# A change to a kernel

A Trainium2 kernel in raw Bass. Each change is traced through the code before it is run; then its result is given, and at the end why.

## The inputs

The reference program's inputs, by name, type and shape:

~~~text
x: float32 [6250, 128]
src: int32 [206250]
dst: int32 [206250]
edge_attr_128: float32 [206250, 128]
edge_attr_4: float32 [206250, 4]
edge_attr_8: float32 [206250, 8]
L0_gnn_W_l: float32 [128, 128]
L0_gnn_b_l: float32 [128]
L0_gnn_W_r: float32 [128, 128]
L0_gnn_b_r: float32 [128]
L0_gnn_W_e: float32 [128, 128]
L0_gnn_att: float32 [8, 16]
L0_gnn_b_att: float32 [128]
L0_gnn_W1: float32 [128, 512]
L0_gnn_b1: float32 [512]
L0_gnn_W2: float32 [512, 128]
L0_gnn_b2: float32 [128]
L0_gnn_g1: float32 [128]
L0_gnn_be1: float32 [128]
L0_gnn_g2: float32 [128]
L0_gnn_be2: float32 [128]
L1_gnn_W1_0e: float32 [32, 64]
L1_gnn_W1_1o: float32 [32, 64]
L1_gnn_W_mlp1: float32 [8, 64]
L1_gnn_W_mlp2: float32 [64, 64]
L1_gnn_Wp_00: float32 [64, 32]
L1_gnn_Wp_01: float32 [64, 32]
L1_gnn_Wp_10: float32 [64, 32]
L1_gnn_Wp_11: float32 [64, 32]
L1_gnn_W2_0e: float32 [64, 32]
L1_gnn_W2_1o: float32 [64, 32]
~~~

## The kernel

This version passes the check below. Parts that the changes do not touch are left out, as marked.

~~~python
import numpy as np
from contextlib import ExitStack
import concourse.bass as bass
from concourse import mybir
F32 = mybir.dt.float32
BF16 = mybir.dt.bfloat16
I32 = mybir.dt.int32
ALU = mybir.AluOpType
ACT = mybir.ActivationFunctionType
P = 128
N, E, D, H = 6250, 206250, 128, 8
O = D // H
OX = O + 1
FF = 4 * D
FC = FF // P
MUL, RADIAL, HID = 32, 8, 64
V3 = 3 * MUL
TG = 4
GE = TG * P
G = -(-E // GE)
T = G * TG
E_PAD = G * GE
# ... lines 23 to 27 left out
BLOCKS = BATCHES * NB + 1
PARTS = 3
NARROW = P // PARTS
U = 8
PEEL = G % U + U
# ... lines 33 to 40 left out
class Step:
    def __init__(self, at, i=0, stride=U):
        self.at, self.i, self.stride = at, i, stride
    def back(self, n):
        return Step(self.at - n, self.i, self.stride)
    def index(self, scale=1, plus=0):
        base = self.at * scale + plus
        return base if isinstance(self.i, int) else self.i * (self.stride * scale) + base
    def uses(self, n=1, by=1):
        base = (self.at // n + 1) * by
        return base if isinstance(self.i, int) else self.i * (self.stride // n * by) + base
    def slot(self, n):
        return self.at % n
def at_least(eng, sem, value):
    if not isinstance(value, int) or value > 0:
        eng.wait_ge(sem, value)
def steps(eng, total, peel, unroll, tail, body, last=0):
    for k in range(peel):
        body(Step(k, 0, unroll), lambda lag, k=k: 0 <= k - lag < total)
    with eng.Fori(0, (total - last - peel) // unroll) as i:
        for u in range(unroll):
            body(Step(peel + u, i, unroll), lambda lag: True)
    for k in range(total - last, total + tail):
        body(Step(k, 0, unroll), lambda lag, k=k: 0 <= k - lag < total)
def by_width(eng, narrow, run):
    flag = eng.value_load(narrow[0:1, 0:1], min_val=0, max_val=1)
    with eng.If(flag > 0):
# ... lines 68 to 92 stand in the diff
class Ring:
# ... lines 94 to 109 stand in the diff
        for t in range(TG):
# ... lines 111 to 122 stand in the diff
    return [Step(g, 0, k.stride) for g, at in enumerate(MESSAGE_AT) if at + later == k.at]
def closing(k, lag, live):
    if not live(lag):
        return None
    s, j, n = place(k.back(lag))
    return (s, n, k.back(lag)) if j == n - 1 else None
def bc(ap, axis, n):
    ap = ap.unsqueeze(axis)
    shape = list(ap.shape)
    shape[axis] = n
    return ap.broadcast_to(shape)
def set_up(nc, sb, q, out, acc, ring):
    with ExitStack() as ctx:
        def tile(name, shape, dt=F32):
            return ctx.enter_context(nc.sbuf_tensor("set_" + name, shape, dt))
        used = []
        def sem(name):
            used.append(ctx.enter_context(nc.semaphore("set_" + name)))
            return used[-1]
        BN = NB * P
        CHUNKS = [0, 1, 4, 7, 10, BATCHES]
        SLOTS = 4
        rows = tile("rows", [P, SLOTS, NB, D])
        parts = tile("parts", [P, SLOTS, NB, PARTS, D], BF16)
        proj = ctx.enter_context(nc.psum_tensor("set_proj", [P, 8, BN], F32))
# ... lines 148 to 152 left out
        last_all, same = tile("last_all", [H, T], I32), tile("same", [H, 2, G + 1])
        span, widest = tile("span", [1, G]), tile("widest", [1, 1])
# ... lines 155 to 167 left out
        def in_each(name):
            return q[name].rearrange("(a n) -> a n", a=1).partition_broadcast(P).rearrange("p a n -> p (a n)")
        consts = [(dst_tiles[:, :], q["dst_tiles"]),
                  (base_all[:, :], q["dst_tiles"][0:1, :].partition_broadcast(P).rearrange("p a n -> p (a n)")),
                  (sb["tile_base"][:, :], q["dst_tiles"][0:1, :]),
                  (last_all[:, :], q["dst_tiles"][P - 1:P, :].partition_broadcast(H).rearrange("p a n -> p (a n)")),
# ... lines 174 to 177 left out
                  (sb["W_e"][:, :], q["L0_gnn_W_e"])]
# ... lines 179 to 186 left out
        with nc.Block() as block:
            @block.sync
            def _(sp):
                sp.dma_start(sb["W_l"][:, :], q["L0_gnn_W_l"]).then_inc(weights_loaded, 16)
                for c, loaded in enumerate(x_loaded):
                    cols = slice(CHUNKS[c] * BN, CHUNKS[c + 1] * BN)
                    sp.dma_start(sb["xT"][:, cols], q["xT"][:, cols]).then_inc(loaded, 16)
                    if c == 0:
                        sp.dma_start(sb["b_l"][:, :], in_each("L0_gnn_b_l")).then_inc(weights_loaded, 16)
                for n in range(BATCHES):
                    sp.wait_ge(rows_ready, n + 1)
                    sp.dma_start(nodes("xl", n), rows[:, n % SLOTS, :, :]).then_inc(xl_stored[n % SLOTS], 16)
# ... lines 199 to 201 left out
            def _(pe):
# ... lines 203 to 208 left out
                        last = nc.tensor.matmul(proj[:, n % 8, t * D:(t + 1) * D], sb["xT"][:, (n * NB + t) * P:(n * NB + t + 1) * P], sb["W_l"][:, :], start=True, stop=True)
                    last.then_inc(xl_projected, 1)
            @block.scalar
            def _(act):
# ... lines 213 to 216 left out
                for to, of in consts:
                    act.dma_start(to, of).then_inc(consts_loaded, 16)
            @block.gpsimd
            def _(pool):
                pool.memset(sb["ident"][:, :], 0.0).then_inc(masks, 1)
                pool.memset(sb["att_block"][:, :], 1.0).then_inc(masks, 1)
                pool.iota(p_i[:, :], pattern=[[0, 1]], base=0, channel_multiplier=1).then_inc(masks, 1)
                pool.iota(iota_i[:, :], pattern=[[1, P]], base=0, channel_multiplier=0).then_inc(masks, 1)
                pool.wait_ge(masks, 4)
                pool.affine_select(out=sb["ident"][:, :], in_=sb["ident"][:, :], compare_op=ALU.not_equal, fill=1.0,
                                   base=0, pattern=[[-1, P]], channel_multiplier=1).then_inc(masks, 1)
                pool.affine_select(out=sb["att_block"][:, :], in_=sb["att_block"][:, :], compare_op=ALU.is_ge, fill=0.0,
                                   base=0, pattern=[[-O, H]], channel_multiplier=1).then_inc(masks, 1)
                pool.wait_ge(masks, 6)
                pool.affine_select(out=sb["att_block"][:, :], in_=sb["att_block"][:, :], compare_op=ALU.is_ge, fill=0.0,
                                   base=O - 1, pattern=[[O, H]], channel_multiplier=-1).then_inc(masks, 1)
            @block.vector
            def _(dve):
# ... lines 235 to 242 left out
                dve.tensor_copy(sb["row"][:, :], p_i[:, :])
# ... lines 244 to 246 left out
                for n in range(BATCHES):
                    dve.wait_ge(xl_projected, n + 1)
                    at_least(dve, xl_stored[n % SLOTS], n // SLOTS * 16)
                    nc.vector.tensor_tensor(rows[:, n % SLOTS, :, :], proj[:, n % 8, :].rearrange("p (t f) -> p t f", f=D), bc(sb["b_l"][:, :], 1, NB), ALU.add).then_inc(rows_ready, 1)
                dve.tensor_tensor(limit_sb[:, :], lines[:, 1:], lines[:, 0:TL * P], ALU.is_equal).then_inc(chain, 1)
                dve.wait_ge(chain, 1)
                dve.tensor_scalar(limit_sb[:, :], limit_sb[:, :], 2 * BIG, -BIG, ALU.mult, ALU.add).then_inc(limits_ready, 1)
        with nc.Block() as block:
            @block.sync
            def _(sp):
# ... lines 257 to 260 left out
                sp.dma_start(q["limit"][0:E_PAD].rearrange("(p n) -> p n", p=LINES), limit_sb[:, :]).then_inc(limits_stored, 16)
                sp.dma_start(q["limit"][E_PAD:E_PAD + 1].rearrange("(a n) -> a n", a=1), last_limit[:, :]).then_inc(limits_stored, 16)
                for n in range(BATCHES):
                    sp.wait_ge(parts_ready, n + 1)
                    sp.dma_start(nodes("xr_parts", n), parts[:, n % SLOTS, :, :, :].rearrange("p t c f -> p t (c f)")).then_inc(parts_stored[n % SLOTS], 16)
                for to, of in later:
                    sp.dma_start(to, of).then_inc(ring.later_loaded, 16)
# ... lines 268 to 272 left out
            def _(pool):
# ... lines 274 to 276 left out
            def _(pe):
                pe.wait_ge(consts_loaded, 16 * len(consts))
                for n in range(BATCHES):
                    at_least(pe, parts_ready, n - 7)
                    nc.tensor.matmul(proj[:, n % 8, :], ones_row[:, :], b_r_row[:, :], start=True, stop=False)
                    for t in range(NB):
                        last = nc.tensor.matmul(proj[:, n % 8, t * D:(t + 1) * D], sb["xT"][:, (n * NB + t) * P:(n * NB + t + 1) * P], sb["W_r"][:, :], start=False, stop=t == NB - 1)
                    last.then_inc(xr_projected, 1)
            @block.scalar
            def _(act):
                for n in range(BATCHES + 1):
                    if n < BATCHES:
                        act.wait_ge(xr_projected, n + 1)
                        at_least(act, parts_stored[n % SLOTS], n // SLOTS * 16)
                        nc.scalar.activation(parts[:, n % SLOTS, :, 0, :], proj[:, n % 8, :].rearrange("p (t f) -> p t f", f=D), ACT.Copy).then_inc(high_ready, 1)
                    if n:
                        g = n - 1
                        act.wait_ge(rest_ready, g + 1)
                        nc.scalar.activation(parts[:, g % SLOTS, :, 1, :], proj[:, g % 8, :].rearrange("p (t f) -> p t f", f=D), ACT.Copy).then_inc(mid_ready, 1)
            @block.vector
            def _(dve):
# ... lines 298 to 312 left out
                dve.tensor_tensor(same[:, 0, 0:G], group_first, group_last, ALU.is_equal).then_inc(selects, 1)
                dve.tensor_tensor(same[:, 1, 1:G], group_first[:, 1:G], group_last[:, 0:G - 1], ALU.is_equal).then_inc(selects, 1)
# ... lines 315 to 320 left out
                dve.tensor_scalar(sb["narrow"][:, :], widest[:, :], float(NARROW), None, ALU.is_lt)
                dve.tensor_copy(sb["dst_pos"][:, :], dst_tiles[:, :])
                dve.tensor_copy(sb["first_pos"][:, :], group_first).then_inc(chain, 1)
                dve.tensor_scalar(sb["pass_on"][:, :], base_all[:, :], sb["row"][:, :], None, ALU.is_gt).then_inc(chain, 1)
                dve.tensor_tensor(sb["csel"][:, :], same[:, 0, 0:G], same[:, 1, 0:G], ALU.mult).then_inc(selects, 1)
                short = [(0, FIRST)] + [(sum(SIZES[:n]), sum(SIZES[:n + 1])) for n in range(len(SIZES) - len(LAST), len(SIZES))]
                for lo, hi in short:
                    dve.tensor_tensor(sb["dsel"][:, lo:hi][:, ::-1], same[:, 0, lo:hi], same[:, 1, lo + 1:hi + 1], ALU.mult).then_inc(selects, 1)
                def by_block(ap):
                    return ap.rearrange("p (s j) -> p s j", j=B)
                dve.tensor_tensor(by_block(sb["dsel"][:, FIRST:SHORT])[:, :, ::-1], by_block(same[:, 0, FIRST:SHORT]), by_block(same[:, 1, FIRST + 1:SHORT + 1]), ALU.mult).then_inc(selects, 1)
                dve.wait_ge(chain, 6)
                dve.tensor_scalar(sb["keep"][:, :], base_all[:, :], sb["row"][:, :], None, ALU.is_le)
                dve.tensor_scalar(sb["att_block"][:, :], sb["att_block"][:, :], att_col[:, :], None, ALU.mult)
                dve.wait_ge(selects, 5 + len(short))
                dve.tensor_scalar(sb["csel"][:, :], sb["csel"][:, :], 2 * BIG, -BIG, ALU.mult, ALU.add)
                dve.tensor_scalar(sb["dsel"][:, :], sb["dsel"][:, :], 2 * BIG, -BIG, ALU.mult, ALU.add)
        return used
def attention(nc, sb, q, out, acc, ring):
    with ExitStack() as ctx:
        def tile(name, shape, dt=F32):
            return ctx.enter_context(nc.sbuf_tensor("attn_" + name, shape, dt))
        def bank(name, shape):
            return ctx.enter_context(nc.psum_tensor("attn_" + name, shape, F32))
# ... lines 345 to 364 stand in the diff
        ends = tile("ends", [ROWS, 2, B])
        picked = tile("picked", [ROWS, 2, B])
        carry = tile("carry", [ROWS, 2])
        left = tile("left", [H, 2, B + 1])
# ... lines 369 to 381 stand in the diff
        pre_ready, fifth_ready, leaky_ready, logit_ready = sem("pre_ready"), sem("fifth_ready"), sem("leaky_ready"), sem("logit_ready")
        far_ready, exp_ready, factor_ready, msg_ready = sem("far_ready"), sem("exp_ready"), sem("factor_ready"), sem("msg_ready")
        sums_ready, factored, acc_steps = sem("sums_ready"), sem("factored"), sem("acc_steps")
# ... lines 385 to 393 stand in the diff
        @block.sync
        def _(sp):
            def run(wins):
                rows = NARROW * PARTS if wins == 1 else P
                rel_line = q["rel_group"] if wins == 1 else q["rel_tile"]
                def body(k, live):
# ... lines 400 to 424 stand in the diff
            by_width(sp, sb["narrow"], run)
            sp.wait_ge(ring.later_loaded, 16 * LATER)
        @block.gpsimd
        def _(pool):
            def body(k, live):
                if not live(0) or (isinstance(k.i, int) and k.at < EARLY):
                    return
                if not isinstance(k.i, int) or k.at >= NX:
                    pool.wait_ge(msg_ready, k.back(NX).uses())
                    pool.sem_inc(ring.pool_turn, 1)
                ring.gather(pool, k)
            steps(pool, G, PEEL, U, 0, body, sum(LAST))
        @block.tensor
        def _(pe):
            ident = sb["ident"]
# ... lines 440 to 473 stand in the diff
                                                    is_transpose=True, start=False, stop=t == TG - 1)
                        last.then_inc(pre_ready, 1)
                    for g in messages(k, 1, live):
                        pe.wait_ge(msg_ready, g.uses())
                        pe.wait_ge(onehot_ready, g.uses())
# ... lines 479 to 497 stand in the diff
                steps(pe, G, PEEL, U, TAIL, body, sum(LAST))
            by_width(pe, sb["narrow"], run)
# ... lines 500 to 525 stand in the diff
            ident = sb["ident"]
            dve.memset(att_pad[:, :], 0.0).then_inc(zeroed, 1)
            nc.vector.reduce_sum(head_of[:, :], ident[0:ROWS, 0:ROWS].rearrange("p (j h) -> p h j", h=H), mybir.AxisListType.X).then_inc(zeroed, 1)
            nc.vector.reduce_sum(group_of[:, :], ident[0:ROWS, 0:ROWS].rearrange("p (j h) -> p j h", h=H), mybir.AxisListType.X).then_inc(zeroed, 1)
            dve.tensor_copy(heads_of[:, :].rearrange("p (j h) -> p j h", h=H), bc(ident[0:H, 0:H], 1, B)).then_inc(zeroed, 1)
            dve.memset(right[:, :], -BIG).then_inc(zeroed, 1)
            dve.wait_ge(zeroed, 1)
            dve.tensor_copy(att_pad[:, ROWS - H:ROWS], sb["att_block"][:, :]).then_inc(zeroed, 1)
            dve.memset(left[:, 1, :], -BIG).then_inc(zeroed, 1)
            dve.wait_ge(zeroed, 7)
            def run(wins):
# ... lines 537 to 545 stand in the diff
                        block_of = [dve.value_load(sb["tile_block"][0:1, bass.ds(n.index(TG, w), 1)], min_val=0, max_val=BLOCKS - 2) for w in range(wins)]
                        at_least(dve, acc_steps, first)
                        if j == 0:
                            old = acc[:, bass.ds(block_of[0], 1), :, :].rearrange("p b h o -> p (b h) o")
                            nc.vector.tensor_tensor(old, old, bc(turn_ps[:, s.slot(2), FACTORS:FACTORS + H], 2, OX), ALU.mult).then_inc(factored, 1)
                            dve.wait_ge(factored, s.uses())
                        dve.wait_ge(sums_ready, n.uses())
                        for w in range(wins):
                            if w:
                                dve.wait_ge(acc_steps, first + 2 * w)
                            for part in range(2):
                                to = acc[:, bass.ds(block_of[w] + part, 1), :, :].rearrange("p b h o -> p (b h o)")
# ... lines 558 to 565 stand in the diff
                        dve.wait_ge(max_steps, s.index(MS, M_DROP))
# ... lines 567 to 574 stand in the diff
                        nc.vector.tensor_tensor(picked[0:R, :, 0:n], chain, bc(group_of[0:R, 0:n], 1, 2), ALU.mult).then_inc(max_steps, 1)
                        dve.wait_ge(max_steps, s.index(MS, M_PICKED))
                        nc.vector.reduce_sum(carry[0:R, :], picked[0:R, :, 0:n], mybir.AxisListType.X).then_inc(max_steps, 1)
                        dve.wait_ge(max_steps, s.index(MS, M_CARRY))
                        nc.vector.tensor_tensor_scan(turn_ps[0:R, b, :], limit[0:R, b, 0:GE], logit_ps[0:R, b, :],
                                                     carry[0:R, 0:1], ALU.min, ALU.max).then_inc(max_steps, 1)
# ... lines 581 to 588 stand in the diff
                        at_ends = turn_ps[0:H, b, ENDS:ENDS + 2 * B].rearrange("p (a j) -> p a j", a=2)[:, :, 0:n]
                        nc.vector.tensor_copy(left[:, b, B - n:B - n + 1], before).then_inc(max_steps, 1)
                        nc.vector.tensor_tensor_scan(left[:, b, B - n + 1:B + 1], sb["csel"][:, bass.ds(first.index(), n)], at_ends[:, 1, :],
# ... lines 592 to 601 stand in the diff
                                                     -BIG, ALU.min, ALU.max).then_inc(max_steps, 1)
                        dve.wait_ge(max_steps, s.index(MS, M_PREFIX))
                        at_least(dve, max_turns, s.index(MT))
                        nc.vector.tensor_tensor_scan(top[0:R, ::-1], limit[0:R, b, GE:0:-1], turn_ps[0:R, b, ::-1],
                                                     -BIG, ALU.min, ALU.max).then_inc(max_steps, 1)
                        dve.wait_ge(max_steps, s.index(MS, M_LOCAL))
                        nc.vector.tensor_tensor(ends[0:R, :, 0:n], bc(group_of[0:R, 0:n], 1, 2), bc(top[0:R, 0:GE:GE - 1], 2, n), ALU.mult).then_inc(max_steps, 1)
                    for g in messages(k, 0, live):
# ... lines 610 to 626 stand in the diff
    with ExitStack() as ctx:
        def tile(name, shape, dt=F32):
            return ctx.enter_context(nc.sbuf_tensor("upd_" + name, shape, dt))
        def bank(name, shape):
            return ctx.enter_context(nc.psum_tensor("upd_" + name, shape, F32))
        def sem(name):
            return ctx.enter_context(nc.semaphore("upd_" + name))
        BN = NB * P
        x_rows = tile("x_rows", [P, 4, NB, D])
        x_bias = tile("x_bias", [P, 2, NB, D])
        h_bias = tile("h_bias", [P, 2, NB, D])
        shift = tile("shift", [P, D])
        y = tile("y", [P, NB, D])
# ... lines 640 to 658 left out
        resid = sb["xT"][:, :].rearrange("p (t f) -> p t f", f=D)
# ... lines 660 to 675 left out
        block = ctx.enter_context(nc.Block())
        def nodes(table, k):
            return q[table][bass.ds(k.index(BN), BN), :].rearrange("(t p) f -> p t f", p=P)
        @block.sync
        def _(sp):
# ... lines 681 to 688 left out
            for one in done_with:
                sp.sem_clear(one)
            steps(sp, BATCHES, PN, UN, LAGS, body)
            for b in range(2):
                sp.wait_ge(feat_stored[b], Step(BATCHES - 2 + (BATCHES - b) % 2).uses(2, 16))
        @block.gpsimd
        def _(pool):
# ... lines 696 to 700 left out
            def body(k, live):
# ... lines 702 to 705 left out
                if live(1):
# ... lines 707 to 709 left out
                    to = h_bias[:, g.slot(2), :, :]
                    nc.gpsimd.tensor_tensor(to, h[:, g.slot(2), :, :], bc(node_row("g1"), 1, NB), ALU.mult).then_inc(h_scaled, 1)
                    pool.wait_ge(h_scaled, g.uses())
                    nc.gpsimd.tensor_tensor(to, to, bc(shift[:, :], 1, NB), ALU.add).then_inc(h_bias_ready, 1)
                if live(0):
                    rows = x_rows[:, k.slot(4), :, :]
                    pool.wait_ge(x_loaded[k.slot(4)], k.uses(4, 16))
                    at_least(pool, h_ready, k.back(2).uses())
                    nc.gpsimd.tensor_tensor(x_bias[:, k.slot(2), :, :], rows, bc(node_row("b_att"), 1, NB), ALU.add).then_inc(x_bias_ready, 1)
                    pool.wait_ge(x_bias_ready, k.uses())
                    nc.gpsimd.tensor_tensor(rows, rows, bc(node_row("be2"), 1, NB), ALU.add).then_inc(x_be2_ready, 1)
# ... lines 721 to 724 left out
        def _(pe):
# ... lines 726 to 760 left out
        def _(act):
            def body(k, live):
                if live(1):
                    g = k.back(1)
                    at_least(act, ffn_ready, g.back(1).uses())
                    for c in range(FC):
                        act.wait_ge(hidden_ready, g.index(FC, c + 1))
                        nc.scalar.activation(hidden[:, c, :], hidden_ps[:, c % 2, :], ACT.Gelu, bias=sb["b1"][:, c:c + 1]).then_inc(gelu_ready, 1)
                if live(3):
# ... lines 770 to 772 left out
                    nc.scalar.activation(x2T[:, :], x2T_ps[:, :], ACT.Copy).then_inc(x2T_ready, 1)
                if live(0):
                    act.wait_ge(h_turned, k.uses())
                    at_least(act, hidden_ready, k.index(FC))
                    nc.scalar.activation(hT[:, :], hT_ps[:, :], ACT.Identity, scale=sb["norm_columns"][:, 0:1], bias=sb["norm_columns"][:, 1:2]).then_inc(hT_ready, 1)
                if live(3):
# ... lines 779 to 781 left out
                    nc.scalar.activation(feat[:, g.slot(2), :, :], table_ps[:, :, 0:D], ACT.Copy, scale=FEAT_SCALE).then_inc(feat_ready, 1)
            steps(act, BATCHES, PN, UN, LAGS, body)
        @block.vector
        def _(dve):
# ... lines 786 to 798 left out
            def aggregate(chain, norm):
                chain.wait()
                dve.sem_inc(aggregate_turn, 1)
# ... lines 802 to 879 left out
def convolution(nc, sb, q, out, acc):
    with ExitStack() as ctx:
        def tile(name, shape, dt=F32):
            return ctx.enter_context(nc.sbuf_tensor("conv_" + name, shape, dt))
        def bank(name, shape):
            return ctx.enter_context(nc.psum_tensor("conv_" + name, shape, F32))
        def sem(name):
            return ctx.enter_context(nc.semaphore("conv_" + name))
        NX = 8
        ND = 4
        HE = GE // 2
        DX = 2 * D
        idx = [tile(f"idx{b}", [P, TG], I32) for b in range(ND)]
        rows = tile("rows", [P, NX, TG, D])
        radial = tile("radial", [2 * RADIAL, ND, HE])
        edge4 = tile("edge4", [P, T, 4])
        onehot = tile("onehot", [P, 2, TG, P])
# ... lines 897 to 911 left out
        onehot_ready, hid1_ready, gelu1_ready, hid2_ready, gelu2_ready = sem("onehot_ready"), sem("hid1_ready"), sem("gelu1_ready"), sem("hid2_ready"), sem("gelu2_ready")
        w_ready, scaled_ready, products, vals_ready = sem("w_ready"), sem("scaled_ready"), sem("products"), sem("vals_ready")
        sums_ready, acc_steps = sem("sums_ready"), sem("acc_steps")
# ... lines 915 to 918 left out
        def _(sp):
# ... lines 920 to 932 left out
        def _(pool):
# ... lines 934 to 948 left out
        def _(pe):
            def run(wins):
                def body(k, live):
                    if live(4):
# ... lines 953 to 956 left out
                        for t in range(TG):
                            to = sums_ps[:, g.slot(2), 0:DX] if wins == 1 else sums_ps[:, t // 2, t % 2 * DX:(t % 2 + 1) * DX]
# ... lines 959 to 979 left out
        def _(act):
            act.wait_ge(edge4_loaded, 16)
            def body(k, live):
                if live(2):
# ... lines 984 to 986 left out
                    for t in range(TG):
                        nc.scalar.activation(scaled[:, g.slot(2), t, :], w_ps[:, g.slot(2), t, 0:2 * MUL], ACT.Copy,
                                             scale=edge4[:, bass.ds(g.index(TG, t), 1), 0:1].rearrange("p t c -> p (t c)")).then_inc(scaled_ready, 1)
# ... lines 990 to 1000 left out
        def _(dve):
# ... lines 1002 to 1004 left out
            def run(wins):
                def body(k, live):
# ... lines 1007 to 1012 left out
                    if live(5):
                        g = k.back(5)
                        first = g.index(2 * wins)
                        for w in range(wins):
                            at = dve.value_load(sb["tile_block"][0:1, bass.ds(g.index(TG, w), 1)], min_val=0, max_val=BLOCKS - 2)
# ... lines 1018 to 1027 left out
                    if live(3):
# ... lines 1029 to 1034 left out
                        to, w = vals[:, s, :, :], w_ps[:, s, :, :]
# ... lines 1036 to 1051 left out
def finish_nodes(nc, sb, q, out, acc):
    with ExitStack() as ctx:
        def tile(name, shape, dt=F32):
            return ctx.enter_context(nc.sbuf_tensor("fin_" + name, shape, dt))
        def bank(name, shape):
            return ctx.enter_context(nc.psum_tensor("fin_" + name, shape, F32))
        def sem(name):
            return ctx.enter_context(nc.semaphore("fin_" + name))
        FULL = N // (NB * P)
# ... lines 1061 to 1080 left out
        def _(pe):
# ... lines 1082 to 1098 left out
        def _(act):
# ... lines 1100 to 1107 left out
        def _(pool):
# ... lines 1109 to 1115 left out
        def _(dve):
# ... lines 1117 to 1146 left out
        def _(sp):
# ... lines 1148 to 1155 left out
            for t in range(NB):
                n = min(P, REST - t * P)
                if n > 0:
                    lo = FULL * NB * P + t * P
# ... lines 1160 to 1164 left out
def program(nc, q, out):
    with ExitStack() as ctx:
        def tile(name, shape, dt=F32):
            return ctx.enter_context(nc.sbuf_tensor(name, shape, dt))
        sb = {}
# ... lines 1170 to 1179 left out
        with nc.sbuf_tensor("c_acc_attn", [P, BLOCKS, H, OX], F32) as acc:
# ... lines 1181 to 1185 left out
        with nc.sbuf_tensor("c_acc_conv", [P, BLOCKS, 2 * D], F32) as acc:
            convolution(nc, sb, q, out, acc)
            finish_nodes(nc, sb, q, out, acc)
def conv_weights(w):
# ... lines 1190 to 1201 left out
    for c in range(3):
        lo = MUL * (c + 1)
# ... lines 1204 to 1240 left out
    for name, shape in (("xr_parts", (N_PAD, PARTS * D)), ("rel_group", (E_PAD,)), ("rel_tile", (E_PAD,))):
# ... lines 1242 to 1245 left out
~~~

## The check

Each version is built for the chip and then run in the instruction-level simulator with its race detector on. The run must end, and the outputs must be finite and agree with the reference within bounds. A version can fail by a data race, a semaphore race, a deadlock, NaN or inf, wrong values, a read of memory that it has not written, or a refusal by the build. The simulator fills memory that was never written with NaN and refuses most reads of bytes that still belong to an earlier tile.

## Change 1, to the kernel above

~~~diff
--- before.py
+++ after.py
@@ -68,25 +68,25 @@
         run(1)
     with eng.Else():
         run(TG)
-B = 12
-SPAN = 2 * B
+B = 8
+RING = 3 * B
+SPAN = 2 * RING
 FIRST = G % B if G % B else B
-LAST = [8, 4]
-SIZES = [FIRST] + [B] * ((G - FIRST) // B - 1) + LAST
+LAST = [B, B]
+SIZES = [FIRST] + [B] * ((G - FIRST) // B - len(LAST)) + LAST
 WHERE = [(s, j) for s, n in enumerate(SIZES) for j in range(n)]
-STEADY = B + 7
+STEADY = B + 11
 SHORT = G - sum(LAST)
 def message_steps():
     at = []
     for g, (s, j) in enumerate(WHERE):
-        soonest = g - j + SIZES[s] - 1 + 8
+        soonest = g - j + SIZES[s] - 1 + 12
         if g + STEADY < SHORT:
             at.append(g + STEADY)
         else:
             at.append(max(soonest, SHORT, at[-1] + (at[-2] == at[-1])))
     return at
 MESSAGE_AT = message_steps()
-SAME_SLOT = [sum(SIZES[s % 2:s + 1:2]) for s in range(len(SIZES))]
 ROWS = H * B
 EARLY = 7
 LATER = 11
@@ -94,16 +94,16 @@
     def __init__(self, nc, ctx, q):
         self.q = q
         self.idx = ctx.enter_context(nc.sbuf_tensor("ring_idx", [P, 2, B * TG], I32))
-        self.rows = ctx.enter_context(nc.sbuf_tensor("ring_rows", [P, SPAN, TG, D], F32))
+        self.rows = ctx.enter_context(nc.sbuf_tensor("ring_rows", [P, RING, TG, D], F32))
         self.idx_loaded = [ctx.enter_context(nc.semaphore(f"ring_idx_loaded{b}")) for b in range(2)]
-        self.gathered = [ctx.enter_context(nc.semaphore(f"ring_gathered{b}")) for b in range(SPAN)]
+        self.gathered = [ctx.enter_context(nc.semaphore(f"ring_gathered{b}")) for b in range(RING)]
         self.pool_turn = ctx.enter_context(nc.semaphore("ring_pool_turn"))
         self.later_loaded = ctx.enter_context(nc.semaphore("ring_later_loaded"))
     def load(self, eng, s, first, n):
         eng.dma_start(self.idx[:, s.slot(2), 0:n * TG], self.q["src_tiles"][:, bass.ds(first.index(TG), n * TG)]).then_inc(self.idx_loaded[s.slot(2)], 16)
     def gather(self, pool, k):
         s, j, _ = place(k)
-        b = k.slot(SPAN)
+        b = k.slot(RING)
         if j == 0:
             pool.wait_ge(self.idx_loaded[s.slot(2)], s.uses(2, 16))
             pool.sem_inc(self.pool_turn, 1)
@@ -111,12 +111,11 @@
             pool.indirect_dma_start(self.rows[:, b, t, :], None, self.q["xl"][:, :],
                                     bass.IndirectOffsetOnAxis(ap=self.idx[:, s.slot(2), j * TG + t:j * TG + t + 1], axis=0)
                                     ).then_inc(self.gathered[b], 16)
+def every(k, n):
+    return Step(k.at // n, k.i, k.stride // n)
 def place(g):
     s, j = WHERE[g.at]
     return Step(s, g.i, SPAN // B), j, SIZES[s]
-def lines_in_slot(s):
-    base = 16 * SAME_SLOT[s.at]
-    return base if isinstance(s.i, int) else s.i * (16 * B) + base
 def messages(k, later, live):
     if not isinstance(k.i, int):
         return [k.back(STEADY + later)]
@@ -345,20 +344,23 @@
         def sem(name):
             return ctx.enter_context(nc.semaphore("attn_" + name))
         U = SPAN
-        NX = U
+        NX = RING
         ND = 4
+        NP = 3
+        NM = 3
+        NL = 4
         HX = H * OX
         ENDS, CHAIN, DROPS, FACTORS = TG * ROWS, TG * ROWS + 2 * B, TG * ROWS + 4 * B, TG * ROWS + 4 * B + H
         idx, xl_rows, idx_loaded, rows_gathered = ring.idx, ring.rows, ring.idx_loaded, ring.gathered
-        attrT = sb["xT"][:, 0:ND * GE].rearrange("p (b e) -> p b e", b=ND)
-        xr_win = tile("xr_win", [P, ND, TG, PARTS, D], BF16)
-        rel = tile("rel", [P, ND, GE], BF16)
+        attrT = sb["xT"][:, 0:2 * NP * GE].rearrange("p (b e) -> p b e", b=NP)
+        xr_win = sb["xT"][:, 2 * NP * GE:2 * NP * GE + ND * TG * PARTS * D // 2].bitcast(BF16).rearrange("p (b t c f) -> p b t c f", b=ND, t=TG, c=PARTS)
+        rel = tile("rel", [P, NP, 2 * GE], BF16)
         limit = tile("limit", [ROWS, 2, GE + 1])
-        onehot = tile("onehot", [P, 2, TG, P])
+        onehot = tile("onehot", [P, NM, TG, P])
         far = tile("far", [P, TG, P])
-        onehotT = tile("onehotT", [P, 2, GE], BF16)
+        onehotT = tile("onehotT", [P, NL, GE], BF16)
         fifth = tile("fifth", [P, 2, GE])
-        leaky = tile("leaky", [P, 2, GE])
+        leaky = tile("leaky", [P, NL, GE])
         att_pad = tile("att_pad", [P, 2 * ROWS - H])
         top = tile("top", [ROWS, GE])
         head_of, group_of, heads_of = tile("head_of", [ROWS, H]), tile("group_of", [ROWS, B]), tile("heads_of", [H, ROWS])
@@ -369,13 +371,13 @@
         right = tile("right", [H, B + 1])
         drop = tile("drop", [H, 1])
         drop_row = tile("drop_row", [H, P])
-        msg = tile("msg", [P, 2, TG, H, OX])
+        msg = tile("msg", [P, NM, TG, H, OX])
         pre_ps = bank("pre_ps", [P, 2, GE])
         logit_ps = bank("logit_ps", [P, 2, GE])
         turn_ps = bank("turn_ps", [P, 2, GE])
         sums_ps = bank("sums_ps", [P, 2, GE])
-        attr_xr_loaded = [sem(f"attr_xr_loaded{b}") for b in range(ND)]
-        rel_loaded = [sem(f"rel_loaded{b}") for b in range(ND)]
+        pair_loaded = [sem(f"pair_loaded{b}") for b in range(NP)]
+        xr_loaded = [sem(f"xr_loaded{b}") for b in range(ND)]
         limit_loaded = [sem(f"limit_loaded{b}") for b in range(2)]
         zeroed = sem("zeroed")
         onehot_ready, onehotT_ready = sem("onehot_ready"), sem("onehotT_ready")
@@ -385,9 +387,11 @@
         max_steps = sem("max_steps")
         M_PREFIX, M_LOCAL, M_ENDS, M_LEFT0, M_LEFT, M_RIGHT, M_PICKED, M_CARRY, M_CARRIED, M_TOP, M_DROP, M_SHIFT, M_ROW = range(1, 14)
         MS = 13
+        pe_turn = sem("pe_turn")
         max_turns = sem("max_turns")
         T_ENDS, T_CHAIN, T_EXP = 1, 2, 3
         MT = 3
+        LOGITS, LOCAL, ENDINGS, CHAINED, CHAIN_TURN, CARRIED, SHIFTED, TURNED = 4, 5, 6, 7, 8, 9, 10, 11
         TAIL = MESSAGE_AT[-1] + 2 - (G - 1)
         PEEL = FIRST + U
         block = ctx.enter_context(nc.Block())
@@ -400,25 +404,29 @@
                     if not live(0):
                         return
                     b = k.slot(ND)
-                    at_least(sp, pre_ready, k.back(ND).uses())
-                    sp.dma_start(rel[0:rows, b, :], rel_line[bass.ds(k.index(GE), GE)].rearrange("(a n) -> a n", a=1)
-                                 .partition_broadcast(rows).rearrange("p a n -> p (a n)")).then_inc(rel_loaded[b], 16)
-                    sp.dma_start(attrT[:, b, :], q["attrT"][:, bass.ds(k.index(GE), GE)]).then_inc(attr_xr_loaded[b], 16)
+                    if k.at % 2 == 0:
+                        pair, n = every(k, 2), min(2, G - k.at) if isinstance(k.i, int) else 2
+                        at_least(sp, pre_ready, k.back(2 * NP - 1).uses())
+                        sp.dma_start(rel[0:rows, pair.slot(NP), 0:n * GE], rel_line[bass.ds(k.index(GE), n * GE)].rearrange("(a n) -> a n", a=1)
+                                     .partition_broadcast(rows).rearrange("p a n -> p (a n)")).then_inc(pair_loaded[pair.slot(NP)], 16)
+                        sp.dma_start(attrT[:, pair.slot(NP), 0:n * GE], q["attrT"][:, bass.ds(k.index(GE), n * GE)]).then_inc(pair_loaded[pair.slot(NP)], 16)
                     for w in range(wins):
                         base = sp.value_load(sb["tile_base"][0:1, bass.ds(k.index(TG, w), 1)], min_val=0, max_val=N)
+                        if w == 0:
+                            at_least(sp, pre_ready, k.back(ND).uses())
                         if wins == 1:
-                            sp.dma_start(xr_win[0:rows, b, 0, 0, :], q["xr_parts"][bass.ds(base, NARROW), :].rearrange("n (c f) -> (n c) f", c=PARTS)).then_inc(attr_xr_loaded[b], 16)
+                            sp.dma_start(xr_win[0:rows, b, 0, 0, :], q["xr_parts"][bass.ds(base, NARROW), :].rearrange("n (c f) -> (n c) f", c=PARTS)).then_inc(xr_loaded[b], 16)
                         else:
-                            sp.dma_start(xr_win[:, b, w, :, :], q["xr_parts"][bass.ds(base, rows), :].rearrange("n (c f) -> n c f", c=PARTS)).then_inc(attr_xr_loaded[b], 16)
+                            sp.dma_start(xr_win[:, b, w, :, :], q["xr_parts"][bass.ds(base, rows), :].rearrange("n (c f) -> n c f", c=PARTS)).then_inc(xr_loaded[b], 16)
                     s, j, n = place(k)
-                    if j == 0:
-                        at_least(sp, max_steps, s.back(1).index(MS))
-                    if j == n // 2 and 0 < s.at < len(SIZES) - 1:
+                    if j == 2 and 0 < s.at < len(SIZES) - 1:
                         last = k.back(j + 1)
                         sp.wait_ge(rows_gathered[last.slot(NX)], last.uses(NX, 16 * TG))
                         ring.load(sp, s.back(-1), k.back(j - n), SIZES[s.at + 1])
-                    sp.dma_start(limit[j * H:(j + 1) * H, s.slot(2), :], q["limit"][bass.ds(k.index(GE), GE + 1)].rearrange("(a n) -> a n", a=1)
-                                 .partition_broadcast(H).rearrange("p a n -> p (a n)")).then_inc(limit_loaded[s.slot(2)], 16)
+                    if j == n - 2:
+                        first = q["limit"][bass.ds(k.back(j).index(GE), n * GE)]
+                        at_least(sp, max_steps, s.back(1).index(MS))
+                        sp.dma_start(limit[0:n * H, s.slot(2), :], bass.AP(first.tensor, first.offset, [[GE, n], [0, H], [1, GE + 1]])).then_inc(limit_loaded[s.slot(2)], 16)
                 steps(sp, G, PEEL, U, 0, body, sum(LAST))
                 for b in range(2):
                     sp.wait_ge(idx_loaded[b], 16 * len(range(b, len(SIZES), 2)))
@@ -440,34 +448,37 @@
             pe.wait_ge(zeroed, 6)
             def run(wins):
                 def body(k, live):
-                    if live(3):
-                        g = k.back(3)
+                    if live(LOGITS):
+                        g = k.back(LOGITS)
                         s, j, n = place(g)
                         pe.wait_ge(leaky_ready, g.uses())
                         if j == 0:
                             at_least(pe, max_steps, s.back(1).index(MS))
                         lo = (B - 1 - j) * H
-                        nc.tensor.matmul(logit_ps[0:n * H, s.slot(2), :], att_pad[:, lo:lo + n * H], leaky[:, g.slot(2), :], start=j == 0, stop=j == n - 1).then_inc(logit_ready, 1)
-                    if closing(k, 5, live):
-                        s, n, _ = closing(k, 5, live)
+                        nc.tensor.matmul(logit_ps[0:n * H, s.slot(2), :], att_pad[:, lo:lo + n * H], leaky[:, g.slot(NL), :], start=j == 0, stop=j == n - 1).then_inc(logit_ready, 1)
+                    if closing(k, ENDINGS, live):
+                        s, n, _ = closing(k, ENDINGS, live)
                         pe.wait_ge(max_steps, s.index(MS, M_ENDS))
+                        pe.sem_inc(pe_turn, 1)
                         nc.tensor.matmul(turn_ps[0:H, s.slot(2), ENDS:ENDS + 2 * B].rearrange("p (a j) -> p a j", a=2)[:, :, 0:n],
                                          head_of[0:n * H, :], ends[0:n * H, :, 0:n], start=True, stop=True).then_inc(max_turns, 1)
                     if live(1):
                         g = k.back(1)
                         b = g.slot(ND)
-                        pe.wait_ge(attr_xr_loaded[b], g.uses(ND, 16 * (1 + wins)))
+                        pair, o = every(g, 2), g.at % 2 * GE
+                        pe.wait_ge(pair_loaded[pair.slot(NP)], pair.uses(NP, 32))
                         at_least(pe, leaky_ready, g.back(2).uses())
-                        nc.tensor.matmul(pre_ps[:, g.slot(2), :], sb["W_e"][:, :], attrT[:, b, :], start=True, stop=False)
+                        nc.tensor.matmul(pre_ps[:, g.slot(2), :], sb["W_e"][:, :], attrT[:, pair.slot(NP), o:o + GE], start=True, stop=False)
+                        pe.wait_ge(xr_loaded[b], g.uses(ND, 16 * wins))
                         pe.wait_ge(onehotT_ready, g.uses())
                         if wins == 1:
                             rows = NARROW * PARTS
-                            nc.tensor.matmul(pre_ps[:, g.slot(2), :], xr_win[0:rows, b, 0, 0, :], onehotT[0:rows, g.slot(2), :], start=False, stop=False)
+                            nc.tensor.matmul(pre_ps[:, g.slot(2), :], xr_win[0:rows, b, 0, 0, :], onehotT[0:rows, g.slot(NL), :], start=False, stop=False)
                         else:
                             for t in range(TG):
                                 cols = slice(t * P, (t + 1) * P)
                                 for c in range(PARTS):
-                                    nc.tensor.matmul(pre_ps[:, g.slot(2), cols], xr_win[:, b, t, c, :], onehotT[:, g.slot(2), cols], start=False, stop=False)
+                                    nc.tensor.matmul(pre_ps[:, g.slot(2), cols], xr_win[:, b, t, c, :], onehotT[:, g.slot(NL), cols], start=False, stop=False)
                         pe.wait_ge(rows_gathered[g.slot(NX)], g.uses(NX, 16 * TG))
                         for t in range(TG):
                             last = nc.tensor.matmul(pre_ps[:, g.slot(2), t * P:(t + 1) * P], xl_rows[:, g.slot(NX), t, :], ident[:, :],
@@ -479,19 +490,20 @@
                         at_least(pe, acc_steps, g.back(2 if wins == 1 else 1).uses(1, 2 * wins))
                         for t in range(TG):
                             to = sums_ps[:, g.slot(2), 0:HX] if wins == 1 else sums_ps[:, t // 2, t % 2 * 256:t % 2 * 256 + HX]
-                            last = nc.tensor.matmul(to, onehot[:, g.slot(2), t, :], msg[:, g.slot(2), t, :, :].rearrange("p h o -> p (h o)"),
+                            last = nc.tensor.matmul(to, onehot[:, g.slot(NM), t, :], msg[:, g.slot(NM), t, :, :].rearrange("p h o -> p (h o)"),
                                                     start=wins > 1 or t == 0, stop=wins > 1 or t == TG - 1)
                         last.then_inc(sums_ready, 1)
-                    if closing(k, 5, live):
-                        s, n, _ = closing(k, 5, live)
+                    if closing(k, CHAIN_TURN, live):
+                        s, n, _ = closing(k, CHAIN_TURN, live)
                         pe.wait_ge(max_steps, s.index(MS, M_RIGHT))
                         to = turn_ps[0:n * H, s.slot(2), CHAIN:CHAIN + 2 * B].rearrange("p (a j) -> p a j", a=2)
                         nc.tensor.matmul(to[:, 0, 0:n], heads_of[:, 0:n * H], left[:, s.slot(2), B - n:B], start=True, stop=True)
                         nc.tensor.matmul(to[:, 1, 0:n], heads_of[:, 0:n * H], right[:, B - n + 1:B + 1], start=True, stop=True).then_inc(max_turns, 1)
-                    if closing(k, 7, live):
-                        s, n, _ = closing(k, 7, live)
+                    if closing(k, TURNED, live):
+                        s, n, _ = closing(k, TURNED, live)
                         pe.wait_ge(max_steps, s.index(MS, M_ROW))
                         pe.wait_ge(exp_ready, s.uses())
+                        pe.sem_inc(pe_turn, 1)
                         for t in range(TG):
                             nc.tensor.transpose(turn_ps[:, s.slot(2), t * ROWS:t * ROWS + n * H], top[0:n * H, t * P:(t + 1) * P], ident[0:n * H, 0:n * H])
                         nc.tensor.transpose(turn_ps[:, s.slot(2), DROPS:DROPS + H], drop_row[:, :], ident[0:H, 0:H]).then_inc(max_turns, 1)
@@ -500,26 +512,26 @@
         @block.scalar
         def _(act):
             def body(k, live):
-                if closing(k, 8, live):
-                    s, _, _ = closing(k, 8, live)
+                if live(2):
+                    z = k.back(2)
+                    act.wait_ge(pre_ready, z.uses())
+                    at_least(act, leaky_ready, z.back(2).uses())
+                    nc.scalar.activation(fifth[:, z.slot(2), :], pre_ps[:, z.slot(2), :], ACT.Copy, scale=0.2).then_inc(fifth_ready, 1)
+                if closing(k, TURNED + 1, live):
+                    s, _, _ = closing(k, TURNED + 1, live)
                     act.wait_ge(max_turns, s.index(MT, T_EXP))
                     nc.scalar.activation(turn_ps[:, s.slot(2), FACTORS:FACTORS + H], turn_ps[:, s.slot(2), DROPS:DROPS + H], ACT.Exp).then_inc(factor_ready, 1)
-                if closing(k, 7, live):
-                    s, n, _ = closing(k, 7, live)
+                if closing(k, SHIFTED, live):
+                    s, n, _ = closing(k, SHIFTED, live)
                     act.wait_ge(max_steps, s.index(MS, M_SHIFT))
                     nc.scalar.activation(top[0:n * H, :], top[0:n * H, :], ACT.Exp).then_inc(exp_ready, 1)
-                if live(1):
-                    g = k.back(1)
-                    act.wait_ge(pre_ready, g.uses())
-                    at_least(act, leaky_ready, g.back(2).uses())
-                    nc.scalar.activation(fifth[:, g.slot(2), :], pre_ps[:, g.slot(2), :], ACT.Copy, scale=0.2).then_inc(fifth_ready, 1)
                 for g in messages(k, 0, live):
                     at_least(act, onehot_ready, g.back(1).uses())
                     for t in range(TG):
                         nc.scalar.activation(far[:, t, :], sb["iota"][:, :], ACT.Abs, bias=sb["dst_pos"][:, bass.ds(g.index(TG, t), 1)], scale=-1.0).then_inc(far_ready, 1)
                     act.wait_ge(far_ready, g.uses(1, TG))
-                    at_least(act, sums_ready, g.back(2).uses())
-                    nc.scalar.activation(onehot[:, g.slot(2), :, :], far[:, :, :], ACT.Relu, bias=sb["one"][:, :], scale=-1.0).then_inc(onehot_ready, 1)
+                    at_least(act, sums_ready, g.back(NM).uses())
+                    nc.scalar.activation(onehot[:, g.slot(NM), :, :], far[:, :, :], ACT.Relu, bias=sb["one"][:, :], scale=-1.0).then_inc(onehot_ready, 1)
             steps(act, G, PEEL, U, TAIL, body, sum(LAST))
         @block.vector
         def _(dve):
@@ -537,9 +549,10 @@
                 rows, row = (NARROW * PARTS, sb["window_row"]) if wins == 1 else (P, sb["row"])
                 def body(k, live):
                     if live(0):
-                        dve.wait_ge(rel_loaded[k.slot(ND)], k.uses(ND, 16))
-                        at_least(dve, pre_ready, k.back(2).uses())
-                        nc.vector.tensor_scalar(onehotT[0:rows, k.slot(2), :], rel[0:rows, k.slot(ND), :], row[0:rows, :], None, ALU.is_equal).then_inc(onehotT_ready, 1)
+                        pair, o = every(k, 2), k.at % 2 * GE
+                        dve.wait_ge(pair_loaded[pair.slot(NP)], pair.uses(NP, 32))
+                        at_least(dve, pre_ready, k.back(NL).uses())
+                        nc.vector.tensor_scalar(onehotT[0:rows, k.slot(NL), :], rel[0:rows, pair.slot(NP), o:o + GE], row[0:rows, :], None, ALU.is_equal).then_inc(onehotT_ready, 1)
                     for n in messages(k, 2 if wins == 1 else 1, live):
                         s, j, _ = place(n)
                         first = n.index(2 * wins)
@@ -558,8 +571,13 @@
                                 sums = sums_ps[:, n.slot(2), 0:HX] if wins == 1 else sums_ps[:, w // 2, w % 2 * 256:w % 2 * 256 + HX]
                                 nc.vector.scalar_tensor_tensor(out=to, in0=sums, scalar=sb["pass_on" if part else "keep"][:, bass.ds(n.index(TG, w), 1)], in1=to,
                                                                op0=ALU.mult, op1=ALU.add).then_inc(acc_steps, 1)
-                    if closing(k, 7, live):
-                        s, n, g = closing(k, 7, live)
+                    if live(2):
+                        z = k.back(2)
+                        dve.wait_ge(fifth_ready, z.uses())
+                        at_least(dve, logit_ready, z.back(NL).uses())
+                        nc.vector.tensor_tensor(leaky[:, z.slot(NL), :], pre_ps[:, z.slot(2), :], fifth[:, z.slot(2), :], ALU.max).then_inc(leaky_ready, 1)
+                    if closing(k, SHIFTED, live):
+                        s, n, g = closing(k, SHIFTED, live)
                         R, b = n * H, s.slot(2)
                         dve.wait_ge(max_steps, s.index(MS, M_TOP))
                         nc.vector.tensor_scalar(drop[:, :], left[:, b, B - n:B - n + 1], top[0:H, 0:1], 0.0, ALU.subtract, ALU.min).then_inc(max_steps, 1)
@@ -567,8 +585,8 @@
                         nc.vector.tensor_tensor(top[0:R, :], logit_ps[0:R, b, :], top[0:R, :], ALU.subtract).then_inc(max_steps, 1)
                         nc.vector.tensor_scalar(drop_row[:, :], sb["iota"][0:H, :], sb["first_pos"][:, bass.ds(g.back(n - 1).index(), 1)], drop[:, :],
                                                 ALU.is_equal, ALU.mult).then_inc(max_steps, 1)
-                    if closing(k, 6, live):
-                        s, n, _ = closing(k, 6, live)
+                    if closing(k, CARRIED, live):
+                        s, n, _ = closing(k, CARRIED, live)
                         R, b = n * H, s.slot(2)
                         dve.wait_ge(max_turns, s.index(MT, T_CHAIN))
                         chain = turn_ps[0:R, b, CHAIN:CHAIN + 2 * B].rearrange("p (a j) -> p a j", a=2)[:, :, 0:n]
@@ -581,8 +599,8 @@
                         dve.wait_ge(max_steps, s.index(MS, M_CARRIED))
                         nc.vector.tensor_tensor_scan(top[0:R, ::-1], limit[0:R, b, GE:0:-1], turn_ps[0:R, b, ::-1],
                                                      carry[0:R, 1:2], ALU.min, ALU.max).then_inc(max_steps, 1)
-                    if closing(k, 5, live):
-                        s, n, g = closing(k, 5, live)
+                    if closing(k, CHAINED, live):
+                        s, n, g = closing(k, CHAINED, live)
                         b, first = s.slot(2), g.back(n - 1)
                         before = left[:, 1 - b, B:B + 1]
                         dve.wait_ge(max_turns, s.index(MT, T_ENDS))
@@ -592,10 +610,10 @@
                                                      before, ALU.min, ALU.max).then_inc(max_steps, 1)
                         nc.vector.tensor_tensor_scan(right[:, B - n:B][:, ::-1], sb["dsel"][:, bass.ds(first.index(), n)], at_ends[:, 0, ::-1],
                                                      -BIG, ALU.min, ALU.max).then_inc(max_steps, 1)
-                    if closing(k, 4, live):
-                        s, n, g = closing(k, 4, live)
+                    if closing(k, LOCAL, live):
+                        s, n, g = closing(k, LOCAL, live)
                         R, b = n * H, s.slot(2)
-                        dve.wait_ge(limit_loaded[b], lines_in_slot(s))
+                        dve.wait_ge(limit_loaded[b], s.uses(2, 16))
                         dve.wait_ge(logit_ready, g.uses())
                         at_least(dve, factor_ready, s.back(2).uses())
                         nc.vector.tensor_tensor_scan(turn_ps[0:R, b, :], limit[0:R, b, 0:GE], logit_ps[0:R, b, :],
@@ -610,17 +628,12 @@
                         s, j, _ = place(g)
                         if j == 0:
                             dve.wait_ge(factor_ready, s.uses())
-                        at_least(dve, sums_ready, g.back(2).uses())
-                        to = msg[:, g.slot(2), :, :, :]
+                        at_least(dve, sums_ready, g.back(NM).uses())
+                        to = msg[:, g.slot(NM), :, :, :]
                         weights = turn_ps[:, s.slot(2), 0:TG * ROWS].rearrange("p (t r) -> p t r", t=TG)[:, :, j * H:(j + 1) * H]
                         nc.vector.tensor_copy(to[:, :, :, O], weights)
                         nc.vector.tensor_tensor(to[:, :, :, 0:O], xl_rows[:, g.slot(NX), :, :].rearrange("p t (h o) -> p t h o", o=O),
                                                 bc(weights, 3, O), ALU.mult).then_inc(msg_ready, 1)
-                    if live(1):
-                        z = k.back(1)
-                        dve.wait_ge(fifth_ready, z.uses())
-                        at_least(dve, logit_ready, z.back(2).uses())
-                        nc.vector.tensor_tensor(leaky[:, z.slot(2), :], pre_ps[:, z.slot(2), :], fifth[:, z.slot(2), :], ALU.max).then_inc(leaky_ready, 1)
                 steps(dve, G, PEEL, U, TAIL, body, sum(LAST))
             by_width(dve, sb["narrow"], run)
 def update_nodes(nc, sb, q, out, acc, done_with):
~~~

### Trace

1. Hunks in diff order.
   - Constants: B 12→8, RING=24, SPAN=48, LAST=[8,8], STEADY=19, `soonest` +12; SAME_SLOT is gone.
   - Ring: rows and `gathered` are sized RING, slot(RING).
   - `every` is added and `lines_in_slot` removed.
   - Tiles: attrT and xr_win both become views of xT; rel becomes 3 pair slots; onehot and msg get 3 slots; onehotT and leaky get 4.
   - Semaphores: pair_loaded[3], xr_loaded[4], pe_turn; lags LOGITS..TURNED 4–11.
   - sync: paired rel/attrT loads, moved pre_ready wait, idx load at j==2, one limit DMA per window.
   - PE: lags, waits and slots. ACT: fifth moves first with lag 2. DVE: pair wait, leaky at lag 2 and earlier in the body, new lags, limit wait.

2. Constants. G=403, so FIRST=3 and SIZES=[3]+[8]*48+[8,8], which sums to 403. SHORT=387, PEEL=3+48=51, and the loop runs (403-16-51)/48=7 trips exactly. Stride 48 divides by 24, 4, 3 and 2; a pair's stride 24 divides by 3; a window's stride 6 divides by 2. So every slot is fixed across trips. Loop windows s=1+(at-3)//8 advance by 6 per trip, and dsel blocks 3:387 hold 48 blocks of 8. Counts close.

3. xT views. attrT uses columns 0:3072. xr_win uses 4·4·3·128/2=3072 fp32 columns, up to 6144. xT holds the padded nodes, at least 6250 columns. Bitcast to bf16 gives 6144 elements = 4·4·3·128. Could a later reader want the old xT? Columns 0:2048 were already overwritten in the passing version, and update_nodes loads x_rows and calls xT `resid`. The set-up matmuls that read xT sit in earlier Blocks, before attention's own Block. No printed reader is broken.

4. Space. Per partition, rel +2048, onehot +2048, onehotT +2048, leaky +4096 and msg +2176 make 12416 bytes, against 24576 freed from xr_win. Ring rows stay at 24 slots. Semaphores: 8 become 3+4+1=8. turn_ps columns: ENDS=256, CHAIN=272, DROPS=288, FACTORS=296, end 304, inside a 512-column bank.

5. Pair loads. `if k.at % 2 == 0` loads groups k and k+1. Pair p reuses the slot of groups k-6 and k-5; `k.back(2 * NP - 1).uses()` waits for pre_ready = k-4, so group k-5 is finished. PE's pre of that group waited on onehotT_ready, so DVE's rel read is finished too. Two DMAs add 32, and both consumers wait `pair.uses(NP, 32)`, a full count. k=402 loads n=1, columns 395..402 stay in bounds, and group 402 uses o=0. k=50 in the peel covers 51, the first loop step. Could a later increment meet an earlier wait? DVE's and PE's waits for both groups precede pre_ready of k-5. No.

6. xr_win. Slot k%4, `at_least(sp, pre_ready, k.back(ND).uses())` precedes w==0's DMA, and the later w follow it. The value_load before it reads tile_base only. PE waits 16·wins. Covered.

7. Limit DMA. At j==n-2 the source is n rows of stride 512, each repeated H=8 times, 513 long; the last row ends at 402·512+513 = E_PAD+1, the table's size. The destination has n·H=64 rows, row j·8+h as before. `s.back(1).index(MS)` is (s-1)·13, so windows through s-2 are finished. One DMA gives 16; LOCAL waits `s.uses(2, 16)`. Is the 3-D source against a 2-D destination accepted, and is a loop offset carried in `first.offset`? Element counts and row order agree, but the Trainium skill does not say what the builder demands; this stays a residual risk.

8. Idx and gathers. The load at j==2 waits for gathered of k-3, the last group of window s-1, then loads s+1 into that idx slot. Gather k-3 needs msg_ready of k-27, which is DVE step k-8, so no cycle with sync's step k. The next increment of that gathered slot, group k+21, lies in window s+2, whose idx is loaded later by sync. EARLY=7 used to be FIRST and now reaches window 1, j=3. Windows 0 and 1 are loaded by left-out set-up lines, because the attention body loads only s≥2; with idx slot 1 loaded there, the gather's own idx wait orders it. The order of those hidden loads is not printed.

9. Window stages for end group e: logits e+4, LOCAL e+5, ENDINGS e+6, CHAINED e+7, CHAIN_TURN e+8, CARRIED e+9, SHIFTED e+10, TURNED e+11, factor and first message e+12. With n=8, g=e-7, so g+19=e+12: STEADY matches. Next window's LOCAL is e+13, after SHIFTED, so max_steps keeps 13 per window in order; its ENDINGS at e+14 follow TURNED. LOCAL's write to top waits `s.index(MT)`, hence the earlier transposes. turn_ps bank s%2 is rewritten at e+21, messages end at e+19 and FACTORS is read at e+14. PE, DVE and ACT accesses of that bank alternate through max_steps, max_turns, exp_ready and factor_ready. The skill's rule of one engine per bank and quadrant is met by these waits.

10. Deeper slots. DVE's onehotT waits pre_ready of k-4; leaky waits logit_ready of z-4, issued at PE step k-2. fifth stays at two slots guarded by leaky z-2. pre_ps bank z%2: ACT waits pre_ready, DVE waits fifth_ready, PE waits leaky_ready of g-2. msg and onehot wait sums_ready of g-3. PE pre of k-1 asks leaky k-3, from DVE step k-1. No cycle.

11. Tail. Messages: 368 and 369 at 387, 370 at 388, 371–378 at 390–393, 379–386 at 398–401, 387–394 at 406–409, 395–402 at 414–417. TAIL=417+2-402=17, so steps reach 419, which covers later=2. At step 392 DVE sends 375 and 376; 376 needs sums 373. PE step 392 gives them after acc 371, which DVE does earlier in step 392. Gather 402 needs msg 378, step 393, before PE's use at 403. LOCAL for e=402 is 407, after window 386's messages at 401. With wins=4, sums 372 need acc 371, earlier in DVE's step 391. It advances.

12. pe_turn has only increments and no printed waiter, so it cannot satisfy a wait wrongly. The moved leaky block keeps its fifth_ready and logit_ready waits.

13. Weighing. No printed line gives an unordered access, a partial semaphore count or a cycle. The riskiest new access is the limit load through a hand-built access pattern; its bytes are ordered by `at_least(sp, max_steps, s.back(1).index(MS))` and `limit_loaded` at `s.uses(2, 16)`. What remains is builder acceptance of that pattern, and the hidden early idx loads. The forecast is a pass.

Verdict before the run: it passes the check (chance of passing: 76 in 100).

### Result

The version passed the check. It also gave the right result on a Trainium2 chip.

## Why change 1 passed

A near version deadlocked:

~~~text
DeadlockException: Deadlock detected!
simulate(): machine quiescent with 10 timeline(s) still parked — deadlock:
  Core 0: DVE waits for ACT, ACT waits for DVE.
  The program has branches, so an instruction said to be still to come may never run.
  Core 0: DVE is stuck at I-22798 (EventSemaphore, just before kernel.py:578): attn_fifth_ready (Sem171) is 10 and must be >= 11. ACT I-20079 (Activation, kernel.py:527) would add 1, but comes 2 instructions after I-20076, where ACT is stuck; 104 more instructions would add to it.
[cut]
~~~

From that version to this one:

~~~diff
--- before.py
+++ after.py
@@ -513,4 +513,9 @@
         def _(act):
             def body(k, live):
+                if live(2):
+                    z = k.back(2)
+                    act.wait_ge(pre_ready, z.uses())
+                    at_least(act, leaky_ready, z.back(2).uses())
+                    nc.scalar.activation(fifth[:, z.slot(2), :], pre_ps[:, z.slot(2), :], ACT.Copy, scale=0.2).then_inc(fifth_ready, 1)
                 if closing(k, TURNED + 1, live):
                     s, _, _ = closing(k, TURNED + 1, live)
@@ -521,9 +526,4 @@
                     act.wait_ge(max_steps, s.index(MS, M_SHIFT))
                     nc.scalar.activation(top[0:n * H, :], top[0:n * H, :], ACT.Exp).then_inc(exp_ready, 1)
-                if live(2):
-                    z = k.back(2)
-                    act.wait_ge(pre_ready, z.uses())
-                    at_least(act, leaky_ready, z.back(2).uses())
-                    nc.scalar.activation(fifth[:, z.slot(2), :], pre_ps[:, z.slot(2), :], ACT.Copy, scale=0.2).then_inc(fifth_ready, 1)
                 for g in messages(k, 0, live):
                     at_least(act, onehot_ready, g.back(1).uses())
~~~

The easiest place to break is the order shared by ACT and DVE at a step that is both a `live(2)` step and a `closing(k, SHIFTED, live)` step. DVE now runs the leaky block, with `dve.wait_ge(fifth_ready, z.uses())`, before the SHIFTED block whose second increment is M_SHIFT. ACT's top Exp waits `act.wait_ge(max_steps, s.index(MS, M_SHIFT))`. ACT must therefore issue fifth before that wait, and putting the `if live(2):` block first in its body does so. Each engine's waits block whatever follows them in its own stream: that rule comes from the code's order and the message.

In the near version the Exp came first. The first SHIFTED closing step is k=12: window 0 ends at group 2, SHIFTED is 10, and z=10. DVE needs `fifth_ready` 11 and has 10, the values printed. ACT's increment lies behind its own stop. The cut message does not name ACT's semaphore; likely it is `max_steps`, which DVE would raise only after the leaky block.

In the kernel before the change DVE's leaky block stood last, after its closing blocks, so Exp before fifth was safe there. Fifth itself needs only `pre_ready` of z, issued by PE one step earlier, and `leaky_ready` of z-2, from DVE two steps earlier.

The trace in hindsight. The forecast was right, but no step decided the real hazard. Step 1 noted "fifth moves first"; step 10 said "No cycle" after testing PE against DVE, and step 12 kept leaky's waits, without ACT's Exp wait on M_SHIFT. Step 1 is inexact: attrT was already a view of xT before the change, so only xr_win becomes one. Step 4 is false: "24576 freed from xr_win"; 4·4·3·128 bf16 values are 12288 bytes, 128 less than the 12416 added, while the smaller B takes 640 bytes off the printed idx, att_pad, heads_of, group_of, ends, picked, left and right. Step 5 is false: "columns 395..402"; group 402 covers 205824 to 206335. The result settles step 7's doubt about the access pattern and step 8's about early idx loads, which rested on left-out lines.

To carry over. When a block that waits on another engine moves earlier in one engine's loop body, compare the order of the two engines' blocks at a step where both the moved block and a window-closing block are live.
